# A change to a kernel

A Trainium2 kernel in raw Bass. Each change is traced through the code before it is run; then its result is given, and at the end why.

## The inputs

The reference program's inputs, by name, type and shape:

~~~text
x: float32 [8, 512, 512]
ctx_1024: float32 [8, 77, 512]
mask_SxS2_bk1: bool [512, 77]
mask_BxS2_bf0: bool [8, 77]
L0_attn_W_in: float32 [2048, 512]
L0_attn_W_conv: float32 [1024, 1, 4]
L0_attn_b_conv: float32 [1024]
L0_attn_W_xproj: float32 [64, 1024]
L0_attn_W_dt: float32 [1024, 32]
L0_attn_b_dt: float32 [1024]
L0_attn_A_log: float32 [1024, 16]
L0_attn_D: float32 [1024]
L0_attn_W_out: float32 [512, 1024]
L0_xattn_Wq: float32 [512, 512]
L0_xattn_bq: float32 [512]
L0_xattn_Wk: float32 [512, 512]
L0_xattn_bk: float32 [512]
L0_xattn_Wv: float32 [512, 512]
L0_xattn_bv: float32 [512]
L0_xattn_Wo: float32 [512, 512]
L0_xattn_bo: float32 [512]
L0_ffn_W_r: float32 [512, 512]
L0_ffn_W_k: float32 [512, 512]
L0_ffn_W_v: float32 [512, 512]
L0_ffn_mu_r: float32 [512]
L0_ffn_mu_k: float32 [512]
~~~

## The kernel

This version passes the check below. Parts that the changes do not touch are left out, as marked.

~~~python
import concourse.bass as bass
from concourse import mybir
from contextlib import ExitStack
FP32 = mybir.dt.float32
U8 = mybir.dt.uint8
ALU = mybir.AluOpType
ACT = mybir.ActivationFunctionType
AX = mybir.AxisListType
P = 128
EPS = 1e-5
def mamba_pass(nc, shared, ident, xres, mv, x, x_t, c_dram, w_u, w_res, w_conv, b_conv, w_x, w_dt, a_log, d_skip, w_out, ident_d, x1,
               ctx_t, wk, wv, bk, wq, k_dram, v_dram):
    NB, T, DM = x.shape
    DI = w_u.shape[2]
    NS = a_log.shape[2]
    KT = DM // P
    ND = DI // P
    TT = T // P
    TAPS = w_conv.shape[2]
    TP = TAPS - 1
    DTR = 32
    B0, C0 = DTR + 1, P // 2 + DTR + 1
    NU = NS // 2
    NC = NU // 2
    H = P // 2
    NG = NB * ND
    TOTAL = NG * NU
    AHEAD = 3
    BY_DVE, BY_ACT = (0, 3), (1, 2, 4, 5, 6, 7)
    DECAYS = ((3,), (4,), (5,), (6,), (7,), (), (8, 9), (10,))
    EARLY = 4
    FIRST_U = (0, 2, 4, 5, 6)
    TWO_U = (0, 1, 4)
    MOST = (5, 5, 6, 6)
    NR = 12
    MERGES = 3
    SUMS = (6, 7)
    NSUM = len(SUMS)
    BANK_A, BANK_B = 6, 7
    LAST = NB - 1
    NK = ctx_t.shape[2] // NB
    CTX_PARTS = ((0, 3 * NK), (3 * NK, 6 * NK), (6 * NK, NB * NK))
    V_SLOTS = ((0, 5), (1, 1), (1, 5), (2, 1), (3, 1), (4, 1), (4, 5), (5, 1))
    ctx = ExitStack()
    with ctx:
        def sb(name, shape, dt=FP32):
            return ctx.enter_context(nc.sbuf_tensor("mamba_" + name, shape, dt))
        def sem(name):
            return ctx.enter_context(nc.semaphore(name))
# ... lines 50 to 60 left out
        eps, tick, ones, rstd = small[:, 0:1], small[:, 1:2], small[:, 2:3], small[:, 4:4 + TT]
# ... lines 62 to 74 left out
        ps = ctx.enter_context(nc.psum_tensor("ps", [P, 8, T], FP32))
# ... lines 76 to 130 left out
        v_proj, v_taken = sem("v_proj"), sem("v_taken")
# ... lines 132 to 138 left out
        def ctx_part(i):
            n0, n1 = CTX_PARTS[i]
            return wx[:].rearrange("p d q -> p (d q)")[:, 0:KT * (n1 - n0)].rearrange("p (k n) -> p k n", k=KT)
        def k_rest(j):
            w = 2 * NK
            return vst[j // 3][:, (j % 3) * w:(j % 3 + 1) * w]
# ... lines 145 to 147 left out
        def wu_tile(n):
            if 2 <= n < ND:
                r, half = NR - 4 + n // 2 - 1, n % 2
                return ring[:, r, half, :].rearrange("p (k q) -> p k q", k=KT)
            return wu[n % 2]
        def in_blocks(row):
            return row.rearrange("p (i b t) -> p i b t", i=2, b=TT)
        def y_bank(g):
            return 4 + g % 2
        def o1_bank(tb):
            return BANK_A if tb in (1, 2) else BANK_B
        def dt_bank(b, d):
            return d if b == 0 and d < 2 else 4 + d % 2
# ... lines 161 to 163 left out
            def load_wu(n):
                sp.wait_ge(u_proj, n - ND + 1 if n < ND + 2 else n - 1)
                j = n % ND
                sp.dma_start(wu[n % 2][:], w_u[:, :, j * P:(j + 1) * P]).then_inc(wu_loaded[n % 2], 16)
            def load_first_wu(j):
                sp.dma_start(wu_tile(j)[:], w_u[:, :, j * P:(j + 1) * P]).then_inc(wu_first[j], 16)
            def load_wres(g):
                if g >= 2:
                    sp.wait_ge(r_proj, g - 1)
                sp.dma_start(wres[g % 2][:], w_res[g % ND]).then_inc(wres_loaded[g % 2], 16)
            def load_xt(b):
                if b >= 2:
                    sp.wait_ge(r_proj, (b - 1) * ND)
                sp.dma_start(xt[b % 2][:], x_t[b]).then_inc(xt_loaded[b % 2], 16)
            def store_c(b):
                sp.wait_ge(xdbl_ready, b + 1)
                if b >= 1:
                    for p in range(NC):
                        sp.wait_ge(c_loaded[p], 16 * b)
                sp.dma_start(c_dram, xdbl[C0:C0 + NS, :]).then_inc(c_stored, 16)
            def load_c(b, p):
                if b >= 1:
                    sp.wait_ge(c_done, (b * ND - 1) * NU + 2 * p + 2)
                if p == 0:
                    sp.wait_ge(c_stored, 16 * (b + 1))
                sp.dma_start(c_row[:, 4 * p:4 * p + 4, :],
                             c_dram[4 * p:4 * p + 4, :].unsqueeze(0).broadcast_to([P, 4, T])
                             ).then_inc(c_loaded[p], 16)
            def load_ctx(i):
                if i == 0:
                    sp.wait_ge(x_proj, NB)
                else:
                    sp.wait_ge(v_proj, 3 * i)
                n0, n1 = CTX_PARTS[i]
                sp.dma_start(ctx_part(i), ctx_t[:, :, n0:n1]).then_inc(ctx_loaded[i], 16)
            def load_wv():
                sp.wait_ge(r_proj, LAST * ND)
                sp.dma_start(wv_s[:], wv).then_inc(wv_loaded, 16)
                sp.wait_ge(tap_last, NG)
                sp.dma_start(bcv[:, 0:KT], bk).then_inc(bk_loaded, 16)
            def load_wk():
                sp.wait_ge(o2_proj, LAST * TT)
                sp.dma_start(wk_s, wk).then_inc(wk_loaded, 16)
                sp.dma_start(ctx_u[:, :, 0:6 * NK], ctx_t[:, :, 0:6 * NK]).then_inc(wk_loaded, 16)
            def store_v(i):
                sp.wait_ge(v_taken, i + 1)
                sp.dma_start(v_dram[i], vst[i % 2][0:NK, :]).then_inc(v_stored[i % 2], 16)
            def store_k():
                for j in range(KT):
                    sp.wait_ge(k_taken, j + 1)
                    sp.dma_start(k_dram[:, j, 0:6 * NK], kst[:, j, 0:6 * NK]).then_inc(k_stored, 16)
                for j in range(KT):
                    sp.wait_ge(k_taken, KT + j + 1)
                    sp.dma_start(k_dram[:, j, 6 * NK:], k_rest(j)).then_inc(k_stored, 16)
            def load_next():
                sp.wait_ge(dbu_ready, TOTAL)
                nq = KT * DM
                sp.dma_start(shared[:, 0:nq], wq.rearrange("p k q -> p (k q)")).then_inc(next_loaded, 16)
                sp.wait_ge(stored, 16 * TT)
                for tb in range(TT):
                    sp.dma_start(shared[:, nq + tb * DM:nq + (tb + 1) * DM], x1[0, tb * P:(tb + 1) * P, :]
                                 ).then_inc(next_loaded, 16)
            def store(b, tb):
                sp.wait_ge(normed, b * TT + tb + 1)
                sp.dma_start(x1[b, tb * P:(tb + 1) * P, :], xres[:, tb, :]).then_inc(stored, 16)
            def load_x(b):
                if b >= 1:
                    sp.wait_ge(stored, 16 * TT * b)
                for tb in range(TT):
                    sp.dma_start(xres[:, tb, :], x[b, tb * P:(tb + 1) * P, :]).then_inc(x_loaded, 16)
# ... lines 234 to 336 left out
            def b_columns(b):
                pe.wait_ge(xdbl_ready, b + 1)
                for tb in range(TT):
                    for i in range(2):
                        t0 = (i * TT + tb) * H
                        m = nc.tensor.matmul(ps[i * H:(i + 1) * H, BANK_A, tb * P:tb * P + NS], xdbl[:, t0:t0 + H],
                                             ident[:, B0:B0 + NS], start=True, stop=True, tile_position=(0, i * H))
                m.then_inc(bt_proj, 1)
# ... lines 345 to 429 left out
            def y_transposes(g):
                pe.wait_ge(yt_ready, g + 1)
                pe.wait_ge(du_ready, g + 1)
                for tb in range(TT):
                    m = nc.tensor.matmul(ps[:, y_bank(g), tb * P:(tb + 1) * P], y_t[:, tb * P:(tb + 1) * P], ident[:],
                                         is_transpose=True, start=False, stop=(tb == TT - 1), skip_group_check=True)
                m.then_inc(y_back, 1)
# ... lines 437 to 457 left out
            def out_second(b, tb, bank, ds):
                for d in ds:
                    pe.wait_ge(yg_ready, b * ND + d + 1)
                    m = nc.tensor.matmul(ps[:, bank, :], u[b % 2][:, d, tb * P:(tb + 1) * P], wout[:, d, :],
                                         start=(d == MOST[tb]), stop=(d == ND - 1))
                if ds[-1] == ND - 1:
                    m.then_inc(o2_proj, 1)
# ... lines 465 to 479 left out
            def k_context(j, bank):
                if j == 0:
                    pe.wait_ge(v_taken, NB)
                    pe.wait_ge(wk_loaded, 32)
                for kt in range(KT):
                    m = nc.tensor.matmul(ps[:, bank, 0:6 * NK], wk_s[:, kt, j * P:(j + 1) * P], ctx_u[:, kt, 0:6 * NK],
                                         start=(kt == 0), stop=(kt == KT - 1))
                m.then_inc(k_proj, 1)
            def k_context_rest(j, bank, n0):
                for kt in range(KT):
                    m = nc.tensor.matmul(ps[:, bank, n0:n0 + 2 * NK], wk_s[:, kt, j * P:(j + 1) * P],
                                         ctx_part(2)[:, kt, :], start=(kt == 0), stop=(kt == KT - 1))
                m.then_inc(k_proj, 1)
# ... lines 493 to 602 left out
            def exp_tables():
                nc.scalar.preload_act_table_set("natural_log_exp_and_others")
# ... lines 605 to 616 left out
            def silu_u(n):
                b, j = n // ND, n % ND
                act.wait_ge(taps, TP * (n + 1))
                nc.scalar.activation(u[b % 2][:, j, :], u[b % 2][:, j, :], ACT.Silu).then_inc(u_ready, 1)
            def take_xdbl(b):
                act.wait_ge(x_proj, b + 1)
                if b >= 1:
                    act.wait_ge(c_stored, 16 * b)
                nc.scalar.activation(xdbl[:], ps[:, BANK_A, :], ACT.Identity,
                                     bias=ones[:]).then_inc(xdbl_ready, 1)
            def softplus(b, d):
                act.wait_ge(dt_proj, b * ND + d + 1)
                nc.scalar.activation(delta[:, d % EARLY, :], ps[:, dt_bank(b, d), :], ACT.Softplus).then_inc(delta_ready, 1)
            def take_vt(g):
                act.wait_ge(vt_proj, g + 1)
                nc.scalar.copy(v_t[g % 2][:], ps[:, y_bank(g - 1), :]).then_inc(vt_ready, 1)
# ... lines 633 to 647 left out
            def take_res(g):
                act.wait_ge(r_proj, g + 1)
                if g >= 2:
                    act.wait_ge(yg_ready, g - 1)
                nc.scalar.activation(gate[g % 2][:], ps[:, BANK_B, :], ACT.Silu).then_inc(r_taken, 1)
            def scale_skip(g):
                b, d = g // ND, g % ND
                act.wait_ge(yt_ready, g + 1)
                nc.scalar.activation(ps[:, y_bank(g), :], u[b % 2][:, d, :], ACT.Copy,
                                     scale=dsk[:, d:d + 1]).then_inc(du_ready, 1)
            def take_yt(g):
                act.wait_ge(summed, (g + 1) * NSUM)
                if g >= 1:
                    act.wait_ge(y_back, g)
                nc.scalar.copy(y_t[:], ps[:, y_bank(g), :]).then_inc(yt_ready, 1)
# ... lines 663 to 744 left out
            def take_v(i):
                act.wait_ge(v_proj, i + 1)
                if i >= 2:
                    act.wait_ge(v_stored[i % 2], 16 * (i // 2))
                nc.scalar.copy(vst[i % 2][0:NK, :], ps[0:NK, BANK_A, :]).then_inc(v_taken, 1)
            def take_k(j, bank):
                act.wait_ge(k_proj, j + 1)
                nc.scalar.activation(kst[:, j, 0:6 * NK], ps[:, bank, 0:6 * NK], ACT.Identity,
                                     bias=bcv[:, j:j + 1]).then_inc(k_taken, 1)
            def take_k_rest(j, bank, n0):
                act.wait_ge(k_proj, KT + j + 1)
                nc.scalar.activation(k_rest(j), ps[:, bank, n0:n0 + 2 * NK], ACT.Identity,
                                     bias=bcv[:, j:j + 1]).then_inc(k_taken, 1)
            def norm(b, tb):
                act.wait_ge(shifted, b * TT + tb + 1)
                nc.scalar.activation(xres[:, tb, :], xres[:, tb, :], ACT.Identity, bias=mv[:, tb, 1:2],
                                     scale=rstd[:, tb:tb + 1]).then_inc(normed, 1)
# ... lines 762 to 803 left out
            def take_bcol(b):
                dve.wait_ge(bt_proj, b + 1)
                if b >= 2:
                    dve.wait_ge(diag_act, len(BY_ACT) * (b - 1))
                nc.vector.tensor_copy(b_col[:], ps[:, BANK_A, :].rearrange("p (a c) -> p a c", a=TT)[:, :, 0:NS]
                                      ).then_inc(bcol_ready, 1)
            def make_diag(b, k):
                dve.wait_ge(bcol_ready, b + 1)
                if b >= 1:
                    dve.wait_ge(dbu_ready, (b * ND - 1) * NU + k + 1)
                nc.vector.tensor_tensor(diag_b[:, :, k], eye2[:].unsqueeze(1).unsqueeze(3).broadcast_to([P, TT, H, 2]),
                                        b_col[:, :, 2 * k:2 * k + 2].unsqueeze(2).broadcast_to([P, TT, H, 2]),
                                        ALU.mult).then_inc(diag_ready, 1)
# ... lines 817 to 826 left out
            def gate_y(g):
                b, d = g // ND, g % ND
                dve.wait_ge(r_taken, g + 1)
                dve.wait_ge(y_back, g + 1)
                nc.vector.tensor_tensor(u[b % 2][:, d, :], ps[:, y_bank(g), :], gate[g % 2][:],
                                        ALU.mult).then_inc(yg_ready, 1)
            def add_first(b, tb):
                if tb == 0:
                    dve.wait_ge(x_loaded, 16 * TT * (b + 1))
                dve.wait_ge(o1_proj, b * TT + tb + 1)
                nc.vector.tensor_tensor(xres[:, tb, :], ps[:, o1_bank(tb), :], xres[:, tb, :],
                                        ALU.add).then_inc(z1_done, 1)
# ... lines 839 to 914 left out
        def _(pool):
            def make_v(g):
                b, d = g // ND, g % ND
                pool.wait_ge(delta_ready, g + 1)
                pool.wait_ge(u_ready, g + 1)
                if g >= 1:
                    pool.wait_ge(vt_proj, g)
                nc.gpsimd.tensor_tensor(v[:].rearrange("p b i t -> p i b t"), in_blocks(delta[:, d % EARLY, :]),
                                        in_blocks(u[b % 2][:, d, :]), ALU.mult).then_inc(v_ready, 1)
            def times_c(q):
                g, k = q // NU, q % NU
                if g % ND == 0 and k % 2 == 0:
                    pool.wait_ge(c_loaded[k // 2], 16 * (g // ND + 1))
                pool.wait_ge(scanned, q + 1)
                nc.gpsimd.tensor_tensor(ring[:, q % NR], ring[:, q % NR], c_row[:, 2 * k:2 * k + 2, :],
                                        ALU.mult).then_inc(c_done, 1)
            def merge(g, p):
                src, dst = (g * NU + 2 * p) % NR, (g * NU + 2 * p + 2) % NR
                pool.wait_ge(c_done, g * NU + 2 * p + 4)
                if p >= 1:
                    pool.wait_ge(merged[p - 1], 16 * (g + 1))
                nc.gpsimd.dma_start(ring[:, dst:dst + 2], ring[:, src:src + 2], accum_op=ALU.add).then_inc(merged[p], 16)
            pool.wait_ge(wx_loaded, 16)
            nc.gpsimd.tensor_copy(wx[:, :, C0:C0 + NS], wx[:, :, B0 + NS:B0 + 2 * NS]).then_inc(wx_spread, 1)
            pool.wait_ge(wx_spread, 1)
            nc.gpsimd.tensor_copy(wx[:, :, H:H + DTR + 1], wx[:, :, 0:DTR + 1]).then_inc(wx_spread, 1)
            pool.wait_ge(consts, 5)
            make_v(0)
            for g in range(NG):
                for k in range(NU):
                    if k == 0 and g + 1 < NG:
                        make_v(g + 1)
                    times_c(g * NU + k)
                    if k == 1 and g >= 1:
                        merge(g - 1, 2)
                    if k in (3, 6):
                        merge(g, k // 4)
            merge(NG - 1, 2)
def cross_attention_ffn_pass(nc, shared, ident, xres, mv_last, x1, k_dram, v_dram, attn_mask, pad_mask, wo, bq, bv, bo,
                             wr, wkf, wvf, mu_r, mu_k, out):
    NB, T, DM = x1.shape
    NK = v_dram.shape[1]
    KT = DM // P
    TT = T // P
    DK = 32
    NH = DM // DK
    HB = P // DK
    HW = HB * NK
    SCALE = 1.0 / DK ** 0.5
    MASKED = -3e38
    LIVE = -1e38
    FRONT, FFN, ATTEND = 2 * KT, 3 * KT, NH + KT
    ROW_A = FRONT + FFN + ATTEND
    ROW_V = TT * KT + TT + TT
    def front_a(b):
        return 0 if b == 0 else FRONT if b == 1 else b * ROW_A - FFN
    def q_a(b, j):
        if b == 1:
            return front_a(1) + KT + j + (ATTEND if j >= 2 else 0)
        return front_a(b) + KT + j + (KT if b > 0 and j >= 2 else 0)
    def x2_a(b):
        return LAST_A if b == NB - 1 else ROW_A - FFN + FRONT if b == 0 else front_a(b + 1) + KT + 2
    def ffn_a(b):
        return LAST_A if b == NB - 1 else (b + 1) * ROW_A - FFN + FRONT
    def attend_a(b):
        return b * ROW_A + FRONT + (KT + 2 if b == 0 else 0)
    def scores_v(b):
        return 0 if b == 0 else b * ROW_V - TT
    def out_v(b):
        return b * ROW_V + TT * KT
    LAST_A, LAST_V = attend_a(NB - 1) + ATTEND, out_v(NB - 1) + TT
    ctx = ExitStack()
    with ctx:
        def sb(name, shape, dt=FP32):
            return ctx.enter_context(nc.sbuf_tensor("xf_" + name, shape, dt))
        def sem(name):
            return ctx.enter_context(nc.semaphore("xf_" + name))
        def wait_at_least(eng, s, value):
            if not (isinstance(value, int) and value <= 0):
                eng.wait_ge(s, value)
        wo_s, wr_s, wkf_s, wvf_s = (sb(n, [P, KT, DM]) for n in ("wo", "wr", "wkf", "wvf"))
        wq_s = shared[:, 0:KT * DM].rearrange("p (k q) -> p k q", k=KT)
        k_t = sb("k_t", [P, KT, NB * NK])
# ... lines 998 to 1001 left out
        kf = ot = sb("kf", [P, KT, T])
# ... lines 1003 to 1005 left out
        x2t = sb("x2t", [P, KT, T + 1])
        xr, xk = sb("xr", [P, KT, T]), sb("xk", [P, KT, T])
        r_s = sb("r_s", [P, TT, DM])
        bo_s, bv_s = sb("bo_s", [P, DM]), sb("bv_s", [P, DM])
        bq_s, mur, muk, omr, omk = (sb(n, [P, KT]) for n in ("bq", "mur", "muk", "omr", "omk"))
# ... lines 1011 to 1016 left out
        st6, mv, rstd = sb("st6", [P, TT, 6]), sb("mv", [P, TT, 2]), sb("rstd", [P, TT])
        gst6, gmv, grstd = sb("gst6", [P, TT, 6]), sb("gmv", [P, TT, 2]), sb("grstd", [P, TT])
        rstd_last = sb("rstd_last", [P, TT])
        def x_tile(b):
            return xres if b == NB - 1 else xn[b % 3]
        ps = ctx.enter_context(nc.psum_tensor("xf_ps", [P, 8, T], FP32))
        q_loaded = sem("q_loaded")
        k_loaded = sem("k_loaded")
        v_loaded = sem("v_loaded")
        wo_loaded = sem("wo_loaded")
        w_loaded = sem("w_loaded")
        x_loaded = [sem(f"x_loaded{i}") for i in range(3)]
        last_ln, last_rstd, last_normed = sem("last_ln"), sem("last_rstd"), sem("last_normed")
        zeroed = sem("zeroed")
        consts = sem("consts")
        a_filled, a_taken = sem("a_filled"), sem("a_taken")
        v_filled, v_taken = sem("v_filled"), sem("v_taken")
        biased = sem("biased")
        v_here = sem("v_here")
        masked = sem("masked")
        topped = sem("topped")
        centred = sem("centred")
        exped = sem("exped")
        shares = sem("shares")
        probs = sem("probs")
        scaled = sem("scaled")
        mixed = sem("mixed")
        squared = sem("squared")
        z2_stats = sem("z2_stats")
        rstd2_ln, rstd2 = sem("rstd2_ln"), sem("rstd2")
# ... lines 1047 to 1059 left out
        def _(sp):
            def load(b):
                for tb in range(TT):
                    sp.dma_start(xn[b % 3][:, tb, :], x1[b, tb * P:(tb + 1) * P, :]).then_inc(x_loaded[b % 3], 16)
            def store(b):
                for tb in range(TT):
                    sp.wait_ge(normed3, b * TT + tb + 1)
                    sp.dma_start(out[b, tb * P:(tb + 1) * P, :], x_tile(b)[:, tb, :]).then_inc(stored, 16)
            for dst, src in q_loads:
                sp.dma_start(dst, src).then_inc(q_loaded, 16)
            sp.dma_start(k_t[:], k_dram).then_inc(k_loaded, 16)
            for dst, src in v_loads:
                sp.dma_start(dst, src).then_inc(v_loaded, 16)
            sp.dma_start(wo_s[:], wo).then_inc(wo_loaded, 16)
            load(1)
            for dst, src in loads:
                sp.dma_start(dst, src).then_inc(w_loaded, 16)
            load(2)
            for b in range(NB):
                store(b)
                if b + 3 < NB - 1:
                    sp.wait_ge(stored, (b + 1) * (16 * TT))
                    load(b + 3)
            sp.wait_ge(stored, NB * TT * 16)
        @block.tensor
        def _(pe):
            def a_bank(a):
                wait_at_least(pe, a_taken, a - 4)
            def v_bank(v):
                wait_at_least(pe, v_taken, v - 4)
            def product_a(a, i, lhs_t, rhs):
                a_bank(a + (i + 1))
                for kt in range(KT):
                    m = nc.tensor.matmul(ps[:, (a + i) % 4, :], lhs_t(kt), rhs(kt), start=(kt == 0),
                                         stop=(kt == KT - 1))
                m.then_inc(a_filled, 1)
            def product_v(v, i, lhs_t, rhs):
                v_bank(v + (i + 1))
                for kt in range(KT):
                    m = nc.tensor.matmul(ps[:, 4 + i % 4, :], lhs_t(kt), rhs(kt), start=(kt == 0), stop=(kt == KT - 1))
                m.then_inc(v_filled, 1)
            def transposed(a, i, source):
                a_bank(a + (i + 1))
                for tb in range(TT):
                    m = nc.tensor.transpose(ps[:, (a + i) % 4, tb * P:(tb + 1) * P], source[:, tb, i * P:(i + 1) * P],
                                            ident[:])
                m.then_inc(a_filled, 1)
            def x1_transposes(b):
                if b == NB - 1:
                    pe.wait_ge(last_normed, TT)
                elif b > 0:
                    pe.wait_ge(x_loaded[b % 3], (b // 3 + (b % 3 > 0)) * (16 * TT))
                for kt in range(KT):
                    transposed(front_a(b), kt, x_tile(b))
            def q_product(b, j):
                if j == 0:
                    pe.wait_ge(a_taken, front_a(b) + KT)
                product_a(q_a(b, j), 0, lambda kt: wq_s[:, kt, j * P:(j + 1) * P], lambda kt: x1t[:, kt, :])
            def x2_transposes(b):
                pe.wait_ge(normed2, b * TT + TT)
                for kt in range(KT):
                    transposed(x2_a(b), kt, x_tile(b))
            def scores(b, tb):
                v = scores_v(b)
                if tb == 0:
                    pe.wait_ge(a_taken, q_a(b, KT - 1) + 1)
                for j in range(KT):
                    for i in range(HB):
# ... lines 1128 to 1134 left out
                        if j == KT - 1:
                            m.then_inc(v_filled, 1)
            def ffn_k(b, a, j):
                a_bank(a + (KT + j + 1))
                for kt in range(KT):
                    if j == 0:
                        pe.wait_ge(mixed, b * (2 * KT) + kt + 1)
                    m = nc.tensor.matmul(ps[:, (a + j) % 4, :], wkf_s[:, kt, j * P:(j + 1) * P], xk[:, kt, :],
                                         start=(kt == 0), stop=(kt == KT - 1))
                m.then_inc(a_filled, 1)
            def ffn_r(a, tb):
                product_a(a, 2 * KT + tb, lambda kt: xr[:, kt, tb * P:(tb + 1) * P], lambda kt: wr_s[:, kt, :])
            def ffn_v(b, v):
                pe.wait_ge(squared, b * KT + KT)
                for tb in range(TT):
                    product_v(v, tb, lambda kt: kf[:, kt, tb * P:(tb + 1) * P], lambda kt: wvf_s[:, kt, :])
            def last_out(a, v):
                def x2_columns(tb):
                    pe.wait_ge(normed2, (NB - 1) * TT + tb + 1)
                    for kt in range(KT):
                        a_bank(LAST_A + (kt + 1))
                        m = nc.tensor.transpose(ps[:, (LAST_A + kt) % 4, tb * P:(tb + 1) * P],
                                                x_tile(NB - 1)[:, tb, kt * P:(kt + 1) * P], ident[:])
                        if tb == TT - 1:
                            m.then_inc(a_filled, 1)
                for tb in range(TT):
                    v_bank(v + (tb + 1))
                    for kt in range(KT):
                        if tb == 0 and kt >= KT - 2:
                            pe.wait_ge(a_taken, a + ATTEND + kt - (KT - 1))
                        m = nc.tensor.matmul(ps[:, 4 + tb, :], ot[:, kt, tb * P:(tb + 1) * P], wo_s[:, kt, :],
                                             start=(kt == 0), stop=(kt == KT - 1))
                    m.then_inc(v_filled, 1)
                    if tb >= 2:
                        x2_columns(tb - 2)
                for tb in (TT - 2, TT - 1):
                    x2_columns(tb)
            def attend(b):
                a, v = attend_a(b), out_v(b)
                n = 0
                def values(j, n):
                    pe.wait_ge(a_taken, a + ends[j])
                    a_bank(a + (n + 1))
                    for i in range(HB):
                        h = j * HB + i
                        m = nc.tensor.matmul(ps[i * DK:(i + 1) * DK, (a + n) % 4, :], v_cur[0:NK, h * DK:(h + 1) * DK],
                                             pt[0:NK, h % (2 * HB), :], start=True, stop=True,
                                             tile_position=(0, i * DK))
                    m.then_inc(a_filled, 1)
                if b == 0:
                    pe.wait_ge(wo_loaded, 16)
                pe.wait_ge(probs, b * TT + TT)
                pe.wait_ge(v_here, b + 1)
                ends = []
                for j in range(KT):
                    for i in range(HB):
                        h = j * HB + i
                        a_bank(a + (n + 1))
                        for tb in range(TT):
                            m = nc.tensor.transpose(ps[0:NK, (a + n) % 4, tb * P:(tb + 1) * P], pr[:, tb, h, :], ident[:])
                        m.then_inc(a_filled, 1)
                        n += 1
                    ends.append(n)
                    if j >= 1:
                        values(j - 1, n)
                        n += 1
                values(KT - 1, n)
                if 0 < b < NB - 1:
                    x1_transposes(b + 1)
                if b == NB - 1:
                    last_out(a, v)
                    return
                for kts, ready in ((range(KT - 1), ATTEND - 1), (range(KT - 1, KT), ATTEND)):
                    pe.wait_ge(a_taken, a + ready)
                    for tb in range(TT):
                        if kts[0] == 0:
                            v_bank(v + (tb + 1))
                        for kt in kts:
                            m = nc.tensor.matmul(ps[:, 4 + tb, :], ot[:, kt, tb * P:(tb + 1) * P], wo_s[:, kt, :],
                                                 start=(kt == 0), stop=(kt == KT - 1))
                        if kts[-1] == KT - 1:
                            m.then_inc(v_filled, 1)
            def row(b):
                if b != 1:
                    q_product(b, 0)
                    q_product(b, 1)
                if b > 1:
                    x2_transposes(b - 1)
                q_product(b, 2)
                q_product(b, 3)
                if b == 1:
                    x2_transposes(0)
                if b > 0:
                    a = ffn_a(b - 1)
                    for tb in range(TT - 1):
                        ffn_k(b - 1, a, tb)
                        scores(b, tb)
                    ffn_k(b - 1, a, KT - 1)
                    pe.wait_ge(mixed, (b - 1) * (2 * KT) + 2 * KT)
                    ffn_r(a, 0)
                    scores(b, TT - 1)
                    for tb in range(1, TT):
                        ffn_r(a, tb)
                    ffn_v(b - 1, scores_v(b) + TT * KT)
                else:
                    pe.wait_ge(k_loaded, 16)
                    for tb in range(TT):
                        scores(b, tb)
                        if tb == 2:
                            x1_transposes(1)
                    q_product(1, 0)
                    q_product(1, 1)
                    pe.wait_ge(w_loaded, 16 * len(loads))
                attend(b)
            x1_transposes(0)
            for b in range(NB):
                row(b)
            for j in range(KT):
                ffn_k(NB - 1, LAST_A, j)
            pe.wait_ge(mixed, NB * (2 * KT))
            for tb in range(TT):
                ffn_r(LAST_A, tb)
            ffn_v(NB - 1, LAST_V)
        @block.scalar
        def _(act):
            def exp_tables():
                nc.scalar.preload_act_table_set("natural_log_exp_and_others")
            def front_x(b):
                a = front_a(b)
                for kt in range(KT):
                    act.wait_ge(a_filled, a + (kt + 1))
                    nc.scalar.copy(x1t[:, kt, :], ps[:, kt, :]).then_inc(a_taken, 1)
            def take_q(b, j):
                a = q_a(b, j)
                act.wait_ge(a_filled, a + 1)
                nc.scalar.activation(qt[:, j, :], ps[:, a % 4, :], ACT.Identity,
                                     bias=bq_s[:, j:j + 1]).then_inc(a_taken, 1)
            def rstd_of(stats, n, var, dst, ln_done, done, b):
                act.wait_ge(stats, b * n + n)
                nc.scalar.activation(dst[:], var[:, :, 1], ACT.Ln, bias=eps[:]).then_inc(ln_done, 1)
                act.wait_ge(ln_done, b + 1)
                nc.scalar.activation(dst[:], dst[:], ACT.Exp, scale=-0.5).then_inc(done, 1)
            def take_x2(b):
                a = x2_a(b)
                for kt in range(KT):
                    act.wait_ge(a_filled, a + (kt + 1))
                    nc.scalar.copy(x2t[:, kt, 1:], ps[:, (a + kt) % 4, :]).then_inc(a_taken, 1)
            def scale_x2(b, dst, mu, kts):
                a = x2_a(b)
                for kt in kts:
                    act.wait_ge(a_taken, a + (kt + 1))
                    nc.scalar.activation(dst[:, kt, :], x2t[:, kt, 1:], ACT.Copy,
                                         scale=mu[:, kt:kt + 1]).then_inc(scaled, 1)
            def exp(b, tb):
                act.wait_ge(centred, b * TT + tb + 1)
                nc.scalar.activation(pr[:, tb], pr[:, tb], ACT.Exp).then_inc(exped, 1)
            def take_k(a, j):
                act.wait_ge(a_filled, a + (KT + j + 1))
                nc.scalar.activation(kf[:, j, :], ps[:, j, :], ACT.Relu).then_inc(a_taken, 1)
            def take_r(a, tb):
                act.wait_ge(a_filled, a + (2 * KT + tb + 1))
                nc.scalar.activation(r_s[:, tb, :], ps[:, tb, :], ACT.Sigmoid).then_inc(a_taken, 1)
            def rstd_block(stats, var, dst, ln_done, done, tb):
                act.wait_ge(stats, (NB - 1) * (2 * TT) + 2 * tb + 2)
                nc.scalar.activation(dst[:, tb:tb + 1], var[:, tb, 1:2], ACT.Ln, bias=eps[:]).then_inc(ln_done, 1)
                act.wait_ge(ln_done, NB - 1 + tb + 1)
                nc.scalar.activation(dst[:, tb:tb + 1], dst[:, tb:tb + 1], ACT.Exp, scale=-0.5).then_inc(done, 1)
            def rstd_ffn(b):
                rstd_of(z3_stats, 2 * TT, gmv, grstd, rstd3_ln, rstd3, b)
            def attend(b, before):
                a = attend_a(b)
                n = 0
                def values(j, n):
                    act.wait_ge(a_filled, a + (n + 1))
                    nc.scalar.copy(ot[:, j, :], ps[:, (a + n) % 4, :]).then_inc(a_taken, 1)
                for j in range(KT):
                    for i in range(HB):
                        h = j * HB + i
                        act.wait_ge(a_filled, a + (n + 1))
                        nc.scalar.copy(pt[0:NK, h % (2 * HB), :], ps[0:NK, (a + n) % 4, :]).then_inc(a_taken, 1)
                        n += 1
                    if j == 0 and before:
                        rstd_ffn(b - 1)
                    if j >= 1:
                        values(j - 1, n)
                        n += 1
                values(KT - 1, n)
            def rstd_of_last():
                nc.scalar.activation(rstd_last[:], mv_last[:, :, 1], ACT.Ln, bias=eps[:]).then_inc(last_ln, 1)
                act.wait_ge(last_ln, 1)
                nc.scalar.activation(rstd_last[:], rstd_last[:], ACT.Exp, scale=-0.5).then_inc(last_rstd, 1)
            def row(b):
                if b != 1:
                    front_x(b)
                if b == 0:
                    act.wait_ge(q_loaded, 16 * len(q_loads))
                    act.wait_ge(consts, 5)
                    act.wait_ge(zeroed, 1)
                    rstd_of_last()
                if b > 0:
                    rstd_of(z2_stats, 2 * TT, mv, rstd, rstd2_ln, rstd2, b - 1)
                if b != 1:
                    take_q(b, 0)
                    take_q(b, 1)
                else:
                    take_q(b, 2)
                    take_q(b, 3)
                if b > 0:
                    take_x2(b - 1)
                    scale_x2(b - 1, xk, muk, range(KT))
                if b != 1:
                    take_q(b, 2)
                if b > 0:
                    scale_x2(b - 1, xr, mur, (0, 1))
                if b != 1:
                    take_q(b, 3)
                if b > 0:
                    scale_x2(b - 1, xr, mur, (2, 3))
                for tb in range(TT):
                    exp(b, tb)
                    if b == 0 and tb == 1:
                        front_x(1)
                    if b == 0 and tb >= 2:
                        take_q(1, tb - 2)
                    if b > 0 and tb < 2:
                        take_k(ffn_a(b - 1), 2 * tb)
                        take_k(ffn_a(b - 1), 2 * tb + 1)
                if b > 0:
                    for tb in range(TT):
                        take_r(ffn_a(b - 1), tb)
                    exp_tables()
                attend(b, b > 0)
            exp_tables()
            for b in range(NB):
                row(b)
            for tb in range(TT):
                rstd_block(z2_stats, mv, rstd, rstd2_ln, rstd2, tb)
            take_x2(NB - 1)
            scale_x2(NB - 1, xk, muk, range(KT))
            scale_x2(NB - 1, xr, mur, range(KT))
            for j in range(KT):
                take_k(LAST_A, j)
            for tb in range(TT):
                take_r(LAST_A, tb)
            exp_tables()
            for tb in range(TT):
                rstd_block(z3_stats, gmv, grstd, rstd3_ln, rstd3, tb)
        @block.vector
        def _(dve):
            dve.wait_ge(q_loaded, 16 * len(q_loads))
            nc.vector.tensor_scalar(am[:], am_u[:], MASKED, None, ALU.mult).then_inc(consts, 1)
            nc.vector.tensor_scalar(pm[:], pm_u[:], MASKED, None, ALU.mult).then_inc(consts, 1)
            nc.vector.tensor_scalar(omr[:], mur[:], -1.0, 1.0, ALU.mult, ALU.add).then_inc(consts, 1)
            nc.vector.tensor_scalar(omk[:], muk[:], -1.0, 1.0, ALU.mult, ALU.add).then_inc(consts, 1)
            nc.vector.memset(eps[:], EPS).then_inc(consts, 1)
            dve.wait_ge(consts, 5)
            dve.wait_ge(zeroed, 1)
            def mix(b, which):
                dst, om = ((xk, omk), (xr, omr))[which]
                for kt in range(KT):
                    dve.wait_ge(scaled, b * (2 * KT) + (which * KT + kt + 1))
                    nc.vector.scalar_tensor_tensor(dst[:, kt, :], x2t[:, kt, 0:T], om[:, kt:kt + 1], dst[:, kt, :],
                                                   ALU.mult, ALU.add).then_inc(mixed, 1)
            def shares_of(b, tb):
                n = (b * TT + tb) * 3
                dve.wait_ge(exped, b * TT + tb + 1)
                nc.vector.tensor_reduce(total[:, tb], pr[:, tb], AX.X, ALU.add).then_inc(shares, 1)
                dve.wait_ge(shares, n + 1)
                nc.vector.scalar_tensor_tensor(total[:, tb], top[:, tb], LIVE, total[:, tb], ALU.is_gt,
                                               ALU.mult).then_inc(shares, 1)
                dve.wait_ge(shares, n + 2)
                nc.vector.reciprocal(total[:, tb], total[:, tb]).then_inc(shares, 1)
            def weigh_first(tb):
                dve.wait_ge(shares, tb * 3 + 3)
                nc.vector.tensor_tensor(pr[:, tb], pr[:, tb], total[:, tb].unsqueeze(2).broadcast_to([P, NH, NK]),
                                        ALU.mult).then_inc(probs, 1)
            def softmax(b, first):
                v = scores_v(b)
# ... lines 1413 to 1417 left out
                for tb in range(TT):
                    for i in range(HB):
                        dve.wait_ge(v_filled, v + (tb * HB + i + 1))
                        nc.vector.scalar_tensor_tensor(
                            pr[:, tb].rearrange("p (j i) n -> p i j n", i=HB)[:, i],
                            ps[:, 4 + i, 0:HW].rearrange("p (j n) -> p j n", j=KT), SCALE,
                            mask[:, tb, :].unsqueeze(1).broadcast_to([P, KT, NK]),
                            ALU.mult, ALU.add).then_inc(v_taken, 1)
                    dve.wait_ge(v_taken, v + (tb + 1) * KT)
                    nc.vector.tensor_reduce(top[:, tb], pr[:, tb], AX.X, ALU.max).then_inc(topped, 1)
                    if tb >= 1:
# ... lines 1429 to 1438 left out
            def norms(b, stats_mv, rs, ready, done):
                dve.wait_ge(ready, b + 1)
                for tb in range(TT):
                    nc.vector.tensor_scalar(x_tile(b)[:, tb, :], x_tile(b)[:, tb, :], stats_mv[:, tb, 0:1],
                                            rs[:, tb:tb + 1], ALU.subtract, ALU.mult).then_inc(done, 1)
            def norm_block(stats_mv, rs, ready, done, tb):
                dve.wait_ge(ready, NB - 1 + tb + 1)
                nc.vector.tensor_scalar(x_tile(NB - 1)[:, tb, :], x_tile(NB - 1)[:, tb, :], stats_mv[:, tb, 0:1],
                                        rs[:, tb:tb + 1], ALU.subtract, ALU.mult).then_inc(done, 1)
            def ffn_out(b, a, v):
                dve.wait_ge(a_taken, a + FFN)
                for tb in range(TT):
                    dve.wait_ge(v_filled, v + (tb + 1))
                    nc.vector.tensor_tensor(r_s[:, tb, :], r_s[:, tb, :], ps[:, 4 + tb, :], ALU.mult
                                            ).then_inc(v_taken, 1)
                    dve.wait_ge(v_taken, v + (tb + 1))
                    nc.vector.tensor_tensor(x_tile(b)[:, tb, :], x_tile(b)[:, tb, :], r_s[:, tb, :],
                                            ALU.add).then_inc(z3, 1)
                    dve.wait_ge(z3, b * TT + tb + 1)
                    nc.vector.bn_stats(gst6[:, tb, :], x_tile(b)[:, tb, :]).then_inc(z3_stats, 1)
                    dve.wait_ge(z3_stats, b * (2 * TT) + 2 * tb + 1)
                    nc.vector.tensor_copy(tick[:], eps[:])
                    nc.vector.bn_aggr(gmv[:, tb, :], gst6[:, tb, :]).then_inc(z3_stats, 1)
                    if b == NB - 1 and tb >= 1:
                        norm_block(gmv, grstd, rstd3, normed3, tb - 1)
                if b == NB - 1:
                    norm_block(gmv, grstd, rstd3, normed3, TT - 1)
            def attention_out(b):
                v = out_v(b)
                for tb in range(TT):
                    dve.wait_ge(v_filled, v + (tb + 1))
                    if tb == 0:
                        dve.wait_ge(biased, b * TT + TT)
                    nc.vector.tensor_tensor(x_tile(b)[:, tb, :], x_tile(b)[:, tb, :], ps[:, 4 + tb, :],
                                            ALU.add).then_inc(v_taken, 1)
                    dve.wait_ge(v_taken, v + (tb + 1))
                    nc.vector.bn_stats(st6[:, tb, :], x_tile(b)[:, tb, :]).then_inc(z2_stats, 1)
                    dve.wait_ge(z2_stats, b * (2 * TT) + 2 * tb + 1)
                    nc.vector.tensor_copy(tick[:], eps[:])
                    nc.vector.bn_aggr(mv[:, tb, :], st6[:, tb, :]).then_inc(z2_stats, 1)
                    if b == NB - 1 and tb >= 1:
                        norm_block(mv, rstd, rstd2, normed2, tb - 1)
                if b == NB - 1:
                    norm_block(mv, rstd, rstd2, normed2, TT - 1)
            def norms_of_last():
                dve.wait_ge(last_rstd, 1)
                for tb in range(TT):
                    nc.vector.tensor_scalar(xres[:, tb, :], xres[:, tb, :], mv_last[:, tb, 0:1], rstd_last[:, tb:tb + 1],
                                            ALU.subtract, ALU.mult).then_inc(last_normed, 1)
            def row(b):
                if b > 0:
                    norms(b - 1, mv, rstd, rstd2, normed2)
                softmax(b, b == 0)
                if b == 2:
                    norms_of_last()
                if b > 0:
                    ffn_out(b - 1, ffn_a(b - 1), scores_v(b) + TT * KT)
                    norms(b - 1, gmv, grstd, rstd3, normed3)
                attention_out(b)
            for b in range(NB):
                row(b)
            mix(NB - 1, 0)
            mix(NB - 1, 1)
            ffn_out(NB - 1, LAST_A, LAST_V)
        @block.gpsimd
        def _(pool):
            nc.gpsimd.memset(x2t[:, :, 0:1], 0.0).then_inc(zeroed, 1)
            pool.wait_ge(v_loaded, 16 * len(v_loads))
            def prepare(b):
                pool.wait_ge(a_filled, attend_a(0) + ATTEND if b == 1 else front_a(b) + KT)
                for tb in range(TT):
                    nc.gpsimd.tensor_tensor(x_tile(b)[:, tb, :], x_tile(b)[:, tb, :], bo_s[:],
                                            ALU.add).then_inc(biased, 1)
                nc.gpsimd.tensor_tensor(v_cur[0:NK, :], v_all[0:NK, b, :], bv_s[0:NK, :], ALU.add).then_inc(v_here, 1)
            def centre(b, tb):
                pool.wait_ge(topped, b * TT + tb + 1)
                nc.gpsimd.tensor_tensor(pr[:, tb], pr[:, tb], top[:, tb].unsqueeze(2).broadcast_to([P, NH, NK]),
                                        ALU.subtract).then_inc(centred, 1)
            def weigh(b, tb):
                pool.wait_ge(shares, (b * TT + tb) * 3 + 3)
                nc.gpsimd.tensor_tensor(pr[:, tb], pr[:, tb], total[:, tb].unsqueeze(2).broadcast_to([P, NH, NK]),
                                        ALU.mult).then_inc(probs, 1)
            def squares(b, js):
                for j in js:
                    pool.wait_ge(a_taken, ffn_a(b) + (KT + j + 1))
                    nc.gpsimd.tensor_tensor(kf[:, j, :], kf[:, j, :], kf[:, j, :], ALU.mult).then_inc(squared, 1)
            for b in range(NB):
                prepare(b)
                centre(b, 0)
                centre(b, 1)
                weigh(b, 0)
                if b > 0:
                    squares(b - 1, (0, 1))
                centre(b, 2)
                weigh(b, 1)
                centre(b, 3)
                if b > 0:
                    squares(b - 1, (2, 3))
                    weigh(b, 2)
                    weigh(b, 3)
            squares(NB - 1, range(KT))
def decoder_layer(nc, t, out):
    x = t["x"]
    ns = t["a_log"].shape[2]
    c_dram = nc.dram_tensor("c_rows", (ns, x.shape[1]), FP32).ap()
    x1 = nc.dram_tensor("x1", x.shape, FP32).ap()
    nb, nk, dm = x.shape[0], t["pad_mask"].shape[1], x.shape[2]
    k_dram = nc.dram_tensor("k_heads", (P, dm // P, nb * nk), FP32).ap()
    v_dram = nc.dram_tensor("v_heads", (nb, nk, dm), FP32).ap()
    ctx = ExitStack()
    with ctx:
        shared = ctx.enter_context(nc.sbuf_tensor("shared", [P, x.shape[1] // P * ns * (P // 2)], FP32))
        ident = ctx.enter_context(nc.sbuf_tensor("ident_both", [P, P], FP32))
        xres = ctx.enter_context(nc.sbuf_tensor("x_rows", [P, x.shape[1] // P, dm], FP32))
        mv = ctx.enter_context(nc.sbuf_tensor("x_stats", [P, x.shape[1] // P, 2], FP32))
# ... lines 1554 to 1558 left out
def kernel(**inputs):
# ... lines 1560 to 1563 left out
    def blocks(w, p=P):
        return np.ascontiguousarray(w.reshape(w.shape[0] // p, p, -1).transpose(1, 0, 2))
# ... lines 1566 to 1601 left out
    t = {n: nc.dram_tensor(n, v.shape, mybir.dt.from_np(v.dtype), kind="ExternalInput").ap()
         for n, v in arrays.items()}
    out = nc.dram_tensor("out", a["x"].shape, FP32, kind="ExternalOutput").ap()
# ... lines 1605 to 1608 left out
~~~

## The check

Each version is built for the chip and then run in the instruction-level simulator with its race detector on. The run must end, and the outputs must be finite and agree with the reference within bounds. A version can fail by a data race, a semaphore race, a deadlock, NaN or inf, wrong values, a read of memory that it has not written, or a refusal by the build. The simulator fills memory that was never written with NaN and refuses most reads of bytes that still belong to an earlier tile.

## Change 1, to the kernel above

~~~diff
--- before.py
+++ after.py
@@ -982,6 +982,9 @@
         return 0 if b == 0 else b * ROW_V - TT
     def out_v(b):
         return b * ROW_V + TT * KT
+    HALF, PAIRS = T // 2, KT // 2
+    def half_of(h):
+        return slice(h * HALF, (h + 1) * HALF)
     LAST_A, LAST_V = attend_a(NB - 1) + ATTEND, out_v(NB - 1) + TT
     ctx = ExitStack()
     with ctx:
@@ -1027,6 +1030,7 @@
         w_loaded = sem("w_loaded")
         x_loaded = [sem(f"x_loaded{i}") for i in range(3)]
         last_ln, last_rstd, last_normed = sem("last_ln"), sem("last_rstd"), sem("last_normed")
+        half_scaled, half_mixed, half_k = sem("half_scaled"), sem("half_mixed"), sem("half_k")
         zeroed = sem("zeroed")
         consts = sem("consts")
         a_filled, a_taken = sem("a_filled"), sem("a_taken")
@@ -1148,14 +1152,32 @@
                 pe.wait_ge(squared, b * KT + KT)
                 for tb in range(TT):
                     product_v(v, tb, lambda kt: kf[:, kt, tb * P:(tb + 1) * P], lambda kt: wvf_s[:, kt, :])
+            def last_k(j, h):
+                t0 = j % 2 * HALF
+                for kt in range(KT):
+                    if j == 0:
+                        pe.wait_ge(half_mixed, h * KT + kt + 1)
+                    m = nc.tensor.matmul(ps[:, 4 + h * PAIRS + j // 2, t0:t0 + HALF], wkf_s[:, kt, j * P:(j + 1) * P],
+                                         xk[:, kt, half_of(h)], start=(kt == 0), stop=(kt == KT - 1))
+                if j % 2 == 1:
+                    m.then_inc(half_k, 1)
+            def last_r(tb):
+                if tb == 0:
+                    pe.wait_ge(a_taken, LAST_A + KT)
+                for kt in range(KT):
+                    m = nc.tensor.matmul(ps[:, tb, :], xr[:, kt, tb * P:(tb + 1) * P], wr_s[:, kt, :], start=(kt == 0),
+                                         stop=(kt == KT - 1))
+                m.then_inc(a_filled, KT + 1 if tb == 0 else 1)
             def last_out(a, v):
                 def x2_columns(tb):
                     pe.wait_ge(normed2, (NB - 1) * TT + tb + 1)
                     for kt in range(KT):
-                        a_bank(LAST_A + (kt + 1))
-                        m = nc.tensor.transpose(ps[:, (LAST_A + kt) % 4, tb * P:(tb + 1) * P],
+                        i = tb // 2 * PAIRS + kt // 2
+                        a_bank(LAST_A + (i + 1))
+                        t0 = kt % 2 * HALF + tb % 2 * P
+                        m = nc.tensor.transpose(ps[:, (LAST_A + i) % 4, t0:t0 + P],
                                                 x_tile(NB - 1)[:, tb, kt * P:(kt + 1) * P], ident[:])
-                        if tb == TT - 1:
+                        if tb % 2 == 1 and kt % 2 == 1:
                             m.then_inc(a_filled, 1)
                 for tb in range(TT):
                     v_bank(v + (tb + 1))
@@ -1167,8 +1189,15 @@
                     m.then_inc(v_filled, 1)
                     if tb >= 2:
                         x2_columns(tb - 2)
-                for tb in (TT - 2, TT - 1):
-                    x2_columns(tb)
+                x2_columns(TT - 2)
+                pe.wait_ge(v_taken, LAST_V - PAIRS)
+                for j in range(KT):
+                    last_k(j, 0)
+                    if j == 1:
+                        x2_columns(TT - 1)
+                pe.wait_ge(v_taken, LAST_V)
+                for j in range(KT):
+                    last_k(j, 1)
             def attend(b):
                 a, v = attend_a(b), out_v(b)
                 n = 0
@@ -1249,11 +1278,9 @@
             x1_transposes(0)
             for b in range(NB):
                 row(b)
-            for j in range(KT):
-                ffn_k(NB - 1, LAST_A, j)
-            pe.wait_ge(mixed, NB * (2 * KT))
+            pe.wait_ge(mixed, (NB - 1) * (2 * KT) + KT)
             for tb in range(TT):
-                ffn_r(LAST_A, tb)
+                last_r(tb)
             ffn_v(NB - 1, LAST_V)
         @block.scalar
         def _(act):
@@ -1367,13 +1394,32 @@
             exp_tables()
             for b in range(NB):
                 row(b)
-            for tb in range(TT):
+            def last_x2(h):
+                for i in range(PAIRS):
+                    n = LAST_A + h * PAIRS + i
+                    act.wait_ge(a_filled, n + 1)
+                    nc.scalar.copy(x2t[:, 2 * i:2 * i + 2, 1 + h * HALF:1 + (h + 1) * HALF],
+                                   ps[:, n % 4, :].rearrange("p (k t) -> p k t", k=2)).then_inc(a_taken, 1)
+                for kt in range(KT):
+                    act.wait_ge(a_taken, LAST_A + h * PAIRS + kt // 2 + 1)
+                    nc.scalar.activation(xk[:, kt, half_of(h)], x2t[:, kt, 1 + h * HALF:1 + (h + 1) * HALF], ACT.Copy,
+                                         scale=muk[:, kt:kt + 1]).then_inc(half_scaled, 1)
+            def last_k(h):
+                for i in range(PAIRS):
+                    act.wait_ge(half_k, h * PAIRS + i + 1)
+                    nc.scalar.activation(kf[:, 2 * i:2 * i + 2, half_of(h)],
+                                         ps[:, 4 + h * PAIRS + i, :].rearrange("p (k t) -> p k t", k=2), ACT.Relu
+                                         ).then_inc(a_taken, 1)
+            for tb in range(TT - 1):
                 rstd_block(z2_stats, mv, rstd, rstd2_ln, rstd2, tb)
-            take_x2(NB - 1)
-            scale_x2(NB - 1, xk, muk, range(KT))
-            scale_x2(NB - 1, xr, mur, range(KT))
-            for j in range(KT):
-                take_k(LAST_A, j)
+            last_x2(0)
+            rstd_block(z2_stats, mv, rstd, rstd2_ln, rstd2, TT - 1)
+            last_x2(1)
+            for kt in range(KT):
+                nc.scalar.activation(xr[:, kt, :], x2t[:, kt, 1:], ACT.Copy,
+                                     scale=mur[:, kt:kt + 1]).then_inc(scaled, 1)
+            last_k(0)
+            last_k(1)
             for tb in range(TT):
                 take_r(LAST_A, tb)
             exp_tables()
@@ -1394,6 +1440,16 @@
                 for kt in range(KT):
                     dve.wait_ge(scaled, b * (2 * KT) + (which * KT + kt + 1))
                     nc.vector.scalar_tensor_tensor(dst[:, kt, :], x2t[:, kt, 0:T], om[:, kt:kt + 1], dst[:, kt, :],
+                                                   ALU.mult, ALU.add).then_inc(mixed, 1)
+            def mix_half(h):
+                for kt in range(KT):
+                    dve.wait_ge(half_scaled, h * KT + kt + 1)
+                    nc.vector.scalar_tensor_tensor(xk[:, kt, half_of(h)], x2t[:, kt, half_of(h)], omk[:, kt:kt + 1],
+                                                   xk[:, kt, half_of(h)], ALU.mult, ALU.add).then_inc(half_mixed, 1)
+            def mix_last_r():
+                for kt in range(KT):
+                    dve.wait_ge(scaled, (NB - 1) * (2 * KT) + kt + 1)
+                    nc.vector.scalar_tensor_tensor(xr[:, kt, :], x2t[:, kt, 0:T], omr[:, kt:kt + 1], xr[:, kt, :],
                                                    ALU.mult, ALU.add).then_inc(mixed, 1)
             def shares_of(b, tb):
                 n = (b * TT + tb) * 3
@@ -1479,7 +1535,9 @@
                     if b == NB - 1 and tb >= 1:
                         norm_block(mv, rstd, rstd2, normed2, tb - 1)
                 if b == NB - 1:
+                    mix_half(0)
                     norm_block(mv, rstd, rstd2, normed2, TT - 1)
+                    mix_half(1)
             def norms_of_last():
                 dve.wait_ge(last_rstd, 1)
                 for tb in range(TT):
@@ -1497,8 +1555,7 @@
                 attention_out(b)
             for b in range(NB):
                 row(b)
-            mix(NB - 1, 0)
-            mix(NB - 1, 1)
+            mix_last_r()
             ffn_out(NB - 1, LAST_A, LAST_V)
         @block.gpsimd
         def _(pool):
@@ -1520,7 +1577,7 @@
                                         ALU.mult).then_inc(probs, 1)
             def squares(b, js):
                 for j in js:
-                    pool.wait_ge(a_taken, ffn_a(b) + (KT + j + 1))
+                    pool.wait_ge(a_taken, ffn_a(b) + KT + (j + 1 if b < NB - 1 else PAIRS + j // 2 + 1))
                     nc.gpsimd.tensor_tensor(kf[:, j, :], kf[:, j, :], kf[:, j, :], ALU.mult).then_inc(squared, 1)
             for b in range(NB):
                 prepare(b)
~~~

### Trace

1. Hunks in order.
 - `HALF, PAIRS`, `half_of`: column slices, no memory.
 - Three new semaphores: `half_scaled`, `half_mixed`, `half_k`.
 - PE: `last_k(j, h)` (PSUM banks 4 to 7, `wkf_s`, `xk`), `last_r(tb)` (banks 0 to 3, `xr`, `wr_s`, an `a_filled` increment of `KT + 1`), and `x2_columns` repacked to two `kt` per bank.
 - PE tail of `last_out`: waits on `v_taken`, then `last_k` with `x2_columns(TT - 1)` inside. End of stream: the `ffn_k` loop goes, `ffn_r` becomes `last_r`.
 - ACT: `last_x2(h)`, `last_k(h)`, a split `rstd_block` order and a direct `xr` scaling.
 - DVE: `mix_half`, `mix_last_r`; two `mix` calls removed.
 - Pool: `squares` has a new threshold for the last batch.

2. Constants. T = 512 (a `[P, 8, T]` fp32 tensor fills the 8 banks), and the bank arithmetic fits TT = KT = HB = 4, DM = 512 and NH = 16. Then FRONT 8, FFN 12, ATTEND 20, ROW_A 40, ROW_V 24. LAST_A = 40·NB − 12 and LAST_V = 24·NB − 4, both multiples of 4. HALF = 256, PAIRS = 2.

3. Do the packed transposes match their reader? At tb=0, kt=0, i = 0 and t0 = 0; at tb=1, kt=1, bank 0 and t0 = 384; at tb=3, kt=3, i = 3, bank 3 and t0 = 384. Increments come at odd tb and odd kt: bank 0, bank 1 (tb=1), then bank 2, bank 3 (tb=3). `last_x2(h)` waits for LAST_A + 2h + i + 1 and reads bank 2h+i as `(k t)` with k = kt%2, into `x2t[:, 2i:2i+2, 1+256h:...]`. Order and columns agree. Columns 1..256 and 257..512 fit T+1.

4. Is each bank free? `a_bank(LAST_A + (i + 1))` requires `a_taken` ≥ LAST_A + i − 3, which means slot LAST_A − 4 + i, the earlier user of bank i, has been copied out. During `x2_columns(2)` PE writes banks 2 and 3 while ACT may read 0 and 1, so the banks differ.

5. Banks 4 to 7. `pe.wait_ge(v_taken, LAST_V - PAIRS)` holds after DVE has added blocks 0 and 1, since out_v = LAST_V − 4. This frees banks 4 and 5, exactly where `last_k(j, 0)` writes (4 + j//2). `pe.wait_ge(v_taken, LAST_V)` frees 6 and 7 before `last_k(j, 1)`. DVE reading bank 6 or 7 while PE writes 4 or 5 is not a collision.

6. Two groups share each of these banks. Does j=1's `start` damage j=0? The Trainium skill's PSUM page states that `first_mm` clears bits, not data, in the bank. Group j=0 has issued its `kt == KT - 1` matmul before j=1 starts, and matmuls complete in program order, so nothing of j=0 remains to accumulate. `x2_columns(3)` between j=1 and j=2 goes to banks 2 and 3. Closed.

7. Can the new interleaving lock up?
 - ACT runs `rstd_block` 0, 1, 2, whose statistics DVE produces in its tb loop. DVE's `norm_block` 0, 1, 2 follow in that loop.
 - PE does out 2, `x2_columns(0)`, out 3, `x2_columns(1)`, `x2_columns(2)`; these need normed2 blocks 0 to 2 only.
 - ACT `last_x2(0)` needs LAST_A + 2, given by `x2_columns(1)`; it releases `half_scaled` 1..4.
 - DVE `mix_half(0)` then releases PE's `last_k(0, 0)`.
 - ACT `rstd_block(3)` needs statistics already produced in the tb loop; DVE `norm_block(3)` follows `mix_half(0)`, and PE's `x2_columns(3)` after `last_k(1, 0)` waits for it.
 - `last_x2(1)`, `mix_half(1)` (`half_scaled` 5..8) and `last_k(0, 1)` (`half_mixed` 5..8) follow. No cycle.

8. Token shift. `mix_half(1)` reads x2t columns 256..511; column 256 was written by `last_x2(0)`, the others by `last_x2(1)`. `half_scaled` 4 + kt + 1 comes after ACT's own `act.wait_ge(a_taken, LAST_A + h * PAIRS + kt // 2 + 1)`, so both writes have landed. `mix_half(0)` reads 0..255, with column 0 zeroed under `zeroed`, while `last_x2(1)` writes 257..512. The ranges are disjoint.

9. Older readers of `x2t`, `xk` and `xr`. PE's row(NB-1) waits `mixed` up to (NB−1)·8 and issues the previous `ffn_k` and `ffn_r` before the transposes. ACT's wait on `a_filled` LAST_A + 1 therefore follows the earlier mixes and matmul reads. ACT may scale xk's half 1 while PE reads half 0; the columns are disjoint.

10. `kf = ot` is the same memory. ACT's `last_k(0)` writes it after `half_k` ≥ 1, posted by the second `last_k` matmul group. All output matmuls reading `ot` precede that group in PE order and complete first. `half_k` counts 1, 2 for banks 4, 5 and 3, 4 for 6, 7, matching `h * PAIRS + i + 1`.

11. Pool squares. `a_taken` goes LAST_A + 4 after `last_x2`, then 5, 6 (half 0) and 7, 8 (half 1). The threshold is LAST_A + 4 + 2 + j//2 + 1: 7 for j = 0, 1 and 8 for j = 2, 3. Both halves of every kf column block are present.

12. Does `ffn_v` overwrite banks 4 to 7 under ACT? `v_bank` there no longer covers ACT's read of them. `pe.wait_ge(squared, b * KT + KT)` does: the last square waits for LAST_A + 8, after all four ACT reads.

13. Gate path. `mix_last_r` waits scaled (NB−1)·8 + 1..4; ACT's direct scaling posts these four, after all x2t copies were waited for. `mixed` ends at (NB−1)·8 + 4, the new PE wait. `last_r(0)` waits LAST_A + 4, freeing banks 0 to 3. It adds 5, so `a_filled` goes LAST_A + 4 to 9, what `take_r` tb=0 needs; later ones give 10, 11, 12. `a_taken` ends at LAST_A + 12 = `a + FFN` in `ffn_out`.

14. Is the increment of 5 legal? The Trainium skill's overview gives compute semaphores an increment of 1, set beside the DMA's 16; it does not spell out that another immediate is refused. `then_inc` takes a value. This stays a small residual doubt about the build. The other operands are fp32, element-aligned, with at most three dimensions; ACT and DVE may touch these memories.

15. Partly omitted `softmax`, `rstd_of` and `scores` lines are not judged. No failing step was found. The riskiest access is the reuse of banks 4 to 7 by `ffn_v` after ACT's `last_k` reads, closed by the `squared` wait through the new `squares` threshold. The forecast is a pass, with a little weight on a build refusal or an unseen count.

Verdict before the run: it passes the check (chance of passing: 87 in 100).

### Result

The version passed the check. It also gave the right result on a Trainium2 chip.

## Why change 1 passed

A near version failed with a data race:

~~~text
PsumBankConflict: PSUM bank conflict (core 0): Activation READ(xf_ps) and the earlier PE WRITE(xf_ps) both use PSUM bank 2, partitions 0-31, and nothing orders them: the earlier instruction is PE instruction #8726 and engine Activation is only synchronized with PE instructions through #8724.
Prior Instruction I-20329 :  PE Matmult wait:S[xf_a_taken]>=307 out=[dt.float32@xf_ps_set+1408:[[4096, 128], [1, 128]]] in=[dt.float32@ident_both_set:[[128, 128], [1, 128]], dt.float32@x_rows_set+1664:[[2048, 128], [1, 128]]] start_tensor_calc=True stop_tensor_calc=True is_transpose=True tile_size=(128, 128) tile_position=(0, 0)  update:S[xf_a_filled]++1
[cut]
~~~

From that version to this one:

~~~diff
--- before.py
+++ after.py
@@ -1031,5 +1031,5 @@
         x_loaded = [sem(f"x_loaded{i}") for i in range(3)]
         last_ln, last_rstd, last_normed = sem("last_ln"), sem("last_rstd"), sem("last_normed")
-        half_scaled, half_mixed = sem("half_scaled"), sem("half_mixed")
+        half_scaled, half_mixed, half_k = sem("half_scaled"), sem("half_mixed"), sem("half_k")
         zeroed = sem("zeroed")
         consts = sem("consts")
@@ -1161,5 +1161,5 @@
                                          xk[:, kt, half_of(h)], start=(kt == 0), stop=(kt == KT - 1))
                 if j % 2 == 1:
-                    m.then_inc(a_filled, 1)
+                    m.then_inc(half_k, 1)
             def last_r(tb):
                 if tb == 0:
@@ -1168,5 +1168,5 @@
                     m = nc.tensor.matmul(ps[:, tb, :], xr[:, kt, tb * P:(tb + 1) * P], wr_s[:, kt, :], start=(kt == 0),
                                          stop=(kt == KT - 1))
-                m.then_inc(a_filled, 1)
+                m.then_inc(a_filled, KT + 1 if tb == 0 else 1)
             def last_out(a, v):
                 def x2_columns(tb):
@@ -1407,5 +1407,5 @@
             def last_k(h):
                 for i in range(PAIRS):
-                    act.wait_ge(a_filled, LAST_A + KT + h * PAIRS + i + 1)
+                    act.wait_ge(half_k, h * PAIRS + i + 1)
                     nc.scalar.activation(kf[:, 2 * i:2 * i + 2, half_of(h)],
                                          ps[:, 4 + h * PAIRS + i, :].rearrange("p (k t) -> p k t", k=2), ACT.Relu
~~~

The place most easily broken is ACT's bank 2 read in `last_x2(1)`. PE issues `last_k(0, 0)`, `last_k(1, 0)`, then `x2_columns(TT - 1)`, which completes banks 2 and 3. ACT waits `a_filled` at `LAST_A + 3` before reading bank 2.

In the near version `last_k(1, 0)` also incremented `a_filled`. After `x2_columns(1)` the count is `LAST_A + 2`, so that increment met ACT's wait before the last columns were written.

The message fits. Its wait `xf_a_taken>=307` gives LAST_A = 308, since `a_bank` at i = 2 asks for LAST_A − 1. Offset 1408 is bank 2, column 384: tb = 3, kt = 1. ACT was synchronized only through #8724, likely the last matmul of `last_k(1, 0)`; the two transposes after it then make #8726.

Here `m.then_inc(half_k, 1)` keeps those increments apart, so 311 comes only from bank 2's last transpose. `act.wait_ge(half_k, h * PAIRS + i + 1)` guards the relu reads, and `KT + 1 if tb == 0 else 1` restores the four counts: `a_filled` goes from 312 to 317, as `take_r` needs. The rule is the code's count plus the message's unordered conflict; the Trainium skill's PSUM page makes such bank sharing a hardware error.

The trace in hindsight. The forecast was right. One clause of the trace is false: step 15 counts `rstd_of` among the partly omitted lines, but the `rstd_of` of this pass is printed in full. The other steps hold. Step 3 decides it: its increments for banks 0 to 3 pair with `last_x2`, and step 10 puts the `last_k` increments on `half_k`. The trace never joined the two: that an `a_filled` increment between `x2_columns(2)` and `x2_columns(3)` would release bank 2 early was not considered, and step 4 compared only PE's writes to banks 2 and 3 with ACT's reads of banks 0 and 1. Step 15 named the `ffn_v` reuse of banks 4 to 7 as riskiest, while the near version broke at bank 2. Step 14's doubt over the increment of 5 is settled: the build, the simulator and a chip run accepted it. Step 15 left the unprinted parts of `softmax` and `scores` unjudged.

To carry over. When new work is interleaved between producers that share one counting semaphore, check that every increment arrives in the order its waiter counts; an extra increment in between can release a later slot's reader early.
